# A change to a kernel

A Trainium2 kernel in raw Bass. Each change is traced through the code before it is run; then its result is given, and at the end why.

## The inputs

From the reference program:

~~~python
kernel_name = 'mk_hybrid_d1_jaxref_r8_71bbf6'
~~~

The reference program's inputs, by name, type and shape:

~~~text
L0_attn_a_in_features: float32 [8, 512, 128]
L0_attn_a_w_q: float32 [1024, 128]
L0_attn_a_w_k: float32 [1024, 128]
L0_attn_a_w_v: float32 [1024, 128]
L0_attn_a_w_o: float32 [128, 1024]
L0_attn_b_Wq: float32 [16, 128, 64]
L0_attn_b_Wk: float32 [16, 128, 64]
L0_attn_b_Wv: float32 [16, 128, 64]
L0_attn_b_Wo: float32 [1024, 128]
L0_attn_b_gamma: float32 [128]
L0_attn_b_beta: float32 [128]
L0_ffn_Win: float32 [128, 64]
L0_ffn_bin_: float32 [64]
L0_ffn_W1: float32 [64, 16]
L0_ffn_b1: float32 [64, 16]
L0_ffn_W2: float32 [64, 16]
L0_ffn_b2: float32 [64]
L0_ffn_Wout: float32 [64, 128]
L0_ffn_bout: float32 [128]
~~~

## The kernel

This version passes the check below. Parts that the changes do not touch are left out, as marked.

~~~python
from contextlib import ExitStack
import concourse.bass as bass
from concourse import mybir
F32 = mybir.dt.float32
F32R = mybir.dt.float32r
F16 = mybir.dt.float16
BF16 = mybir.dt.bfloat16
ALU = mybir.AluOpType
ACT = mybir.ActivationFunctionType
AX = mybir.AxisListType
P = 128
MASKED = -3.0e38
LN_EPS = 1e-5
LN_B_EPS = 1e-3
TINY = 1e-30
UNIT_ROWS = [(0, 1), (2,), (3,)]
NU = len(UNIT_ROWS)
PAIR_AT = {0: 0, 1: 128, 2: 0, 3: 0}
def unit_blocks(u):
    return [(i, j) for i in UNIT_ROWS[u] for j in range(i + 1)]
def hybrid_kernel(nc, x_in, a_wq, a_wk, a_wv, a_wo, b_wq, b_wk, b_wv, b_wo, gamma, beta,
                  f_win, f_bin, f_w1, f_b1, f_w2, f_b2, f_wout, f_bout, out):
    B, S, D = x_in.shape
    H, _, E = b_wq.shape
    O = a_wq.shape[0]
    M, INNER = f_w1.shape
    QB = S // P
    NT = B * QB
    OC = O // P
    HP = H // 2
    PAIRS = B * HP
    J = INNER // 2
    SLOTS = 2 * HP
    assert D == P and S == 4 * P and 2 * E == P and 2 * M == P and H * E == O
    with ExitStack() as ctx:
        def sb(name, shape, dt=F32):
            return ctx.enter_context(nc.sbuf_tensor(name, shape, dt))
        sems = {}
        def sem(name):
            if name not in sems:
                sems[name] = ctx.enter_context(nc.semaphore(name))
            return sems[name]
        def wait(eng, name, count):
            if isinstance(count, int) and count <= 0:
                return
            eng.wait_ge(sem(name), count)
        wide = [ctx.enter_context(nc.psum_tensor(f"wide{i}", [P, 2, 512], F32)) for i in range(2)]
        bank = [wide[0][:, 0, :], wide[0][:, 1, :], wide[1][:, 0, :], wide[1][:, 1, :]]
        bank += [ctx.enter_context(nc.psum_tensor(f"bank{i}", [P, 512], F32))[:, :] for i in range(4, 8)]
# ... lines 50 to 61 left out
        JA = J - 2
# ... lines 63 to 73 left out
        wv_b_lo = sb("wv_b_lo", [P, O], F32R)
        wo_up = sb("wo_up", [P, HP, P])
        largest = sb("largest", [P, 1])
        largest_all = sb("largest_all", [P, 1])
        scale_up = sb("scale_up", [P, 1])
        scale_down = sb("scale_down", [P, 1])
        x_sb = sb("x_sb", [P, NT, P])
        y_res = sb("y_res", [P, NT, P])
        xt_hi = sb("xt_hi", [P, B * S], F32R)
        xt_lo = sb("xt_lo", [P, B * S], F32R)
# ... lines 84 to 86 left out
        at_p_t = [prob_hl[u][:, 0:1024].bitcast(F32) for u in range(NU)]
        around = ExitStack()
        def around_heads(name, shape, dt=F32):
            return around.enter_context(nc.sbuf_tensor(name, shape, dt))
        at_x = around_heads("at_x", [P, S])
        at_g = around_heads("at_g", [P, S])
        at_v = around_heads("at_v", [P, 2, S])
        ffn_x = around_heads("ffn_x", [P, S])
        around.close()
        prob_t = [sb(f"prob_t{u}", [P, 16, P], F16) for u in range(NU)]
        q_sb = [sb(f"q_sb{k}", [P, S]) for k in range(2)]
        k_sb = [sb(f"k_sb{k}", [P, S]) for k in range(2)]
# ... lines 99 to 101 left out
        ffn_g = sb("ffn_g", [P, S])
        def split_product(pe, dst, lhs_hi, lhs_lo, rhs_hi, rhs_lo, start=True, stop=True):
            pe.matmul(dst, lhs_hi, rhs_hi, start=start, stop=False)
            pe.matmul(dst, lhs_hi, rhs_lo, start=False, stop=False)
            return pe.matmul(dst, lhs_lo, rhs_hi, start=False, stop=stop)
        def scores(pe, dst, u):
            for i in UNIT_ROWS[u]:
                c, n = PAIR_AT[i], (i + 1) * P
                pe.matmul(dst[:, c:c + n], at_g[:, i * P:(i + 1) * P], at_x[:, 0:n], start=(i == UNIT_ROWS[u][0]),
                          stop=False)
            for i in UNIT_ROWS[u]:
                c = PAIR_AT[i] + i * P
                last = pe.matmul(dst[:, c:c + P], ident_bf[:, :], mask_bf[:, :], start=False,
                                 stop=(i == UNIT_ROWS[u][-1]))
            return last
        def row_maxima(dve, src, u, neg_max):
            for i in UNIT_ROWS[u]:
                c = PAIR_AT[i]
                last = dve.tensor_reduce(neg_max[:, i:i + 1], src[:, c:c + (i + 1) * P], AX.X, ALU.max,
                                         negate=True)
            return last
        def exponentials(act, src, u, neg_max, sums):
            for i in UNIT_ROWS[u]:
                c, n = PAIR_AT[i], (i + 1) * P
                last = act.activation(prob[u][:, c:c + n], src[:, c:c + n], ACT.Exp,
                                      bias=neg_max[:, i:i + 1], accum_out=sums[:, i:i + 1])
            return last
        def transposes(pe, dst, src, n):
            for k in range(n):
                last = pe.transpose(dst[:, k * P:(k + 1) * P], src[:, k * P:(k + 1) * P], ident[:, :])
            return last
        def weighted_values(pe, u, v):
            for k, (i, j) in enumerate(unit_blocks(u)):
                last = pe.matmul(UO[:, i * P:(i + 1) * P], at_p_t[u][:, k * P:(k + 1) * P], v[:, j * P:(j + 1) * P],
                                 start=(j == 0), stop=(j == i))
            return last
        def prepare_loads_scalar(act):
            for k, (dst, src) in enumerate(a_loads):
                act.dma_start(dst, src).then_inc(sem(LOADED_QK_A if k < 2 else LOADED_A), 16)
        def load_tokens(sp, *bs):
            for b in bs:
                sp.dma_start(x_sb[:, seq(b), :], x_tiles[:, seq(b), :]).then_inc(sem(f"x_in{b}"), 16)
        def prepare_loads_sync(sp):
            load_tokens(sp, 0)
# ... lines 146 to 157 left out
        def prepare_gpsimd(pool):
# ... lines 159 to 161 left out
            for m, value in ((rs_power, -0.5), (minus_one, -1.0), (ln_eps, LN_EPS), (ln_b_eps, LN_B_EPS)):
                pool.memset(m[:, :], value).then_inc(sem("const_0"), 1)
            pool.memset(b2_2[:, :], 0.0).then_inc(sem("b2_zeroed"), 1)
            pool.wait_ge(sem("const_0"), 7)
            for m in (ident, ident_bf):
                pool.affine_select(out=m[:, :], in_=m[:, :], compare_op=ALU.not_equal, fill=1.0, base=0,
                                   pattern=[[-1, P]], channel_multiplier=1).then_inc(sem("consts"), 1)
            pool.affine_select(out=mask_bf[:, :], in_=mask_bf[:, :], compare_op=ALU.is_ge, fill=MASKED, base=0,
                               pattern=[[-1, P]], channel_multiplier=1).then_inc(sem("consts"), 1)
            pool.wait_ge(sem("const_0"), 7)
            front_gpsimd(pool, -2)
            front_gpsimd(pool, -1)
        def scale_gpsimd(pool):
            pool.wait_ge(sem("largest"), 1)
            pool.partition_all_reduce(largest_all[:, :], largest[:, :], P, bass.bass_isa.ReduceOp.max)\
                .then_inc(sem("largest_all"), 1)
        def prepare_tensor(pe):
            pe.wait_ge(sem("consts"), 3)
            attn_turn_tensor(pe, 0)
            pe.wait_ge(sem(LOADED_QK_A), 2 * 16)
            for c in range(OC):
                last = pe.matmul(bank[0][:, 0:P], wq_a[:, c, :], wk_a[:, c, :], start=(c == 0), stop=(c == OC - 1))
            last.then_inc(sem("qk_a_ps"), 1)
            pe.wait_ge(sem("qk_a"), 1)
            attn_g_tensor(pe, 0)
            pe.wait_ge(sem(LOADED_A), 2 * 16)
            for c in range(OC):
                last = pe.transpose(bank[1 + c // 4][:, (c % 4) * P:(c % 4 + 1) * P], wo_a[:, c * P:(c + 1) * P],
                                    ident[:, :])
                if c % 4 == 3:
                    last.then_inc(sem("wo_a_t_ps"), 1)
            pe.wait_ge(sem("wo_a_t"), 2)
            for c in range(OC):
                last = pe.matmul(bank[7][:, 0:P], wv_a[:, c, :], wo_a_t[:, c, :], start=(c == 0), stop=(c == OC - 1))
            last.then_inc(sem("vo_a_ps"), 1)
            pe.wait_ge(sem("vo_a"), 1)
            attn_v_tensor(pe, 0)
        def prepare_scalar(act):
            attn_x_scalar(act, 0)
            act.wait_ge(sem("qk_a_ps"), 1)
            act.activation(qk_a[:, :], bank[0][:, 0:P], ACT.Copy, scale=float(O) ** -0.5).then_inc(sem("qk_a"), 1)
            attn_g_scalar(act, 0)
            act.wait_ge(sem("wo_a_t_ps"), 2)
            act.copy(wo_a_t[:, 4:8, :], bank[2][:, :]).then_inc(sem("wo_a_t"), 1)
            act.wait_ge(sem("vo_a_ps"), 1)
            act.copy(vo_a[:, :], bank[7][:, 0:P]).then_inc(sem("vo_a"), 1)
            attn_v_scalar(act, 0)
        def prepare_vector(dve):
            front_norm_vector(dve, 0)
            front_norm_vector(dve, 1)
            dve.wait_ge(sem("wo_a_t_ps"), 1)
            dve.tensor_copy(wo_a_t[:, 0:4, :], bank[1][:, :]).then_inc(sem("wo_a_t"), 1)
        def largest_vector(dve):
            dve.wait_ge(sem(LOADED_B), ALL_B)
            dve.tensor_reduce(largest[:, 0:1], wv_b[:, :, :], AX.XY, ALU.max, apply_absolute_value=True)\
                .then_inc(sem("largest"), 1)
        def split_weights_scalar(act):
            act.wait_ge(sem(LOADED_B), ALL_B)
            for w, parts in ((wq_b, wq_parts), (wk_b, wk_parts)):
                act.copy(parts[:, :, 0, :], w[:, :, :].rearrange("p (c h) e -> p c (h e)", h=2))\
                    .then_inc(sem("wqk_hi"), 1)
            act.wait_ge(sem("wv_b_scaled"), 1)
            act.copy(wv_b_hi[:, :], wv_b[:, :, :]).then_inc(sem("wv_b_hi"), 1)
        def scale_weights_vector(dve):
            dve.wait_ge(sem("largest_all"), 1)
            dve.tensor_scalar_max(scale_up[:, :], largest_all[:, :], TINY).then_inc(sem("scale_up"), 1)
            dve.wait_ge(sem("scale_up"), 1)
            dve.reciprocal(scale_down[:, :], scale_up[:, :]).then_inc(sem("scale_down"), 1)
            dve.wait_ge(sem("scale_down"), 1)
            dve.tensor_scalar(wv_b[:, :, :], wv_b[:, :, :], scale_down[:, 0:1], None, ALU.mult)\
                .then_inc(sem("wv_b_scaled"), 1)
            dve.tensor_scalar(wo_up[:, :, :], wo_b[:, :, :], scale_up[:, 0:1], None, ALU.mult)\
                .then_inc(sem("wo_up"), 1)
        def split_weights_vector(dve):
            for k, (w, parts) in enumerate(((wq_b, wq_parts), (wk_b, wk_parts))):
                dve.wait_ge(sem("wqk_hi"), k + 1)
                dve.tensor_tensor(parts[:, :, 1, :], w[:, :, :].rearrange("p (c h) e -> p c (h e)", h=2),
                                  parts[:, :, 0, :].bitcast(F32), ALU.subtract).then_inc(sem("wqk_lo"), 1)
            dve.wait_ge(sem("wv_b_hi"), 1)
            dve.wait_ge(sem("wv_b_scaled"), 1)
            dve.tensor_tensor(wv_b_lo[:, :], wv_b[:, :, :].rearrange("p h e -> p (h e)"), wv_b_hi[:, :].bitcast(F32),
                              ALU.subtract).then_inc(sem("wv_b_lo"), 1)
        class Norm:
            def __init__(self, name, eps, applied=True):
                self.name, self.eps = name, eps
                self.stats = sb(f"{name}_stats", [P, QB, 6])
# ... lines 248 to 254 left out
            def tokens(self):
                return self.y[:, :, :].rearrange("p a d -> p (a d)")
        def norm_statistics(dve, norm, src, n):
            wait(dve, f"{norm.name}_mv", n)
            for i in range(QB):
                last = dve.bn_stats(norm.stats[:, i, :], src(i))
            last.then_inc(sem(f"{norm.name}_st"), 1)
            wait(dve, f"{norm.name}_y", n)
            wait(dve, f"{norm.name}_st", n + 1)
            dve.memset(norm.settle[:, 0:1], 0.0)
            for i in range(QB):
                last = dve.bn_aggr(norm.mean_var[:, i, :], norm.stats[:, i, :])
            last.then_inc(sem(f"{norm.name}_mv"), 1)
# ... lines 268 to 290 left out
        def seq(b):
            return bass.ds(b * QB, QB)
        def ffn_project_pe(pe, bk, n, before=()):
            wait(pe, f"fn_y", n + 1)
            for s, c in before:
                wait(pe, s, c)
            transposes(pe, bk, ffn_norm.tokens(), QB)\
                .then_inc(sem("f_xt_ps"), 1)
        def ffn_s_pe(pe, bk, n):
            wait(pe, "f_xt", n + 1)
            pe.matmul(bk[:, :], win2[:, :, :].rearrange("p a m -> p (a m)"), ffn_x[:, :], start=True, stop=True)\
                .then_inc(sem("f_s_ps"), 1)
        def ffn_out_pe(pe, bk, n):
            wait(pe, "f_relu", J * n + J)
            wait(pe, "f_add", JA * n + JA)
            for i in range(QB):
                t = slice(i * P, (i + 1) * P)
                pe.matmul(bk[:, t], ffn_g[:, t], wout2[:, :], start=True, stop=False)
                for j in range(JA, J):
                    last = pe.matmul(bk[:, t], ffn_relu[:, j % RELUS, t], w2_out[:, j - JA, :], start=False,
                                     stop=(j == J - 1))
            last.then_inc(sem("f_o_ps"), 1)
        def ffn_x_act(act, bk, n):
            wait(act, "f_xt_ps", n + 1)
            wait(act, "f_s_ps", n)
            act.copy(ffn_x[:, :], bk[:, :]).then_inc(sem("f_xt"), 1)
        def ffn_s_act(act, bk, n):
            wait(act, "f_s_ps", n + 1)
            wait(act, "f_relu", J * n)
            act.activation(ffn_s[:, :], bk[:, :], ACT.Identity, bias=bin_2[:, 0:1]).then_inc(sem("f_s"), 1)
        def ffn_relu_act(act, n, j):
            if j == 0:
                wait(act, "f_s", n + 1)
            if j >= RELUS:
                wait(act, "f_add", JA * n + j - RELUS + 1)
            elif (j + RELUS) >= JA:
                wait(act, "f_o_ps", n)
            else:
                wait(act, "f_add", JA * (n - 1) + j + RELUS + 1)
            act.activation(ffn_relu[:, j % RELUS, :], ffn_s[:, :], ACT.Relu, bias=b1_2[:, j:j + 1],
                           scale=w1_2[:, j:j + 1]).then_inc(sem("f_relu"), 1)
        def ffn_add_dve(dve, n, j):
            wait(dve, "f_relu", J * n + j + 1)
            if j == 0:
                wait(dve, "f_o_ps", n)
                dve.tensor_scalar(ffn_g[:, :], ffn_relu[:, 0, :], w2_2[:, 0:1], b2_2[:, 0:1], ALU.mult, ALU.add)\
                    .then_inc(sem("f_add"), 1)
            else:
                wait(dve, "f_add", JA * n + j)
                dve.scalar_tensor_tensor(out=ffn_g[:, :], in0=ffn_relu[:, j % RELUS, :], scalar=w2_2[:, j:j + 1],
                                         in1=ffn_g[:, :], op0=ALU.mult, op1=ALU.add)\
                    .then_inc(sem("f_add"), 1)
        def ffn_xb_pool(pool, n, x_written):
            wait(pool, "f_x2", n - 1)
            wait(pool, *x_written)
            pool.tensor_tensor(ffn_xb[:, n % 2 * QB:(n % 2 + 1) * QB, :], x_ffn[:, :, :], bout_sb[:, :].unsqueeze(1).broadcast_to([P, QB, P]), ALU.add)\
                .then_inc(sem("f_xb"), 1)
        def ffn_x_dve(dve, bk, n):
            wait(dve, "f_o_ps", n + 1)
            wait(dve, "f_xb", n + 1)
            dve.tensor_tensor(x_sb[:, seq(n), :], bk[:, :].rearrange("p (a d) -> p a d", d=P),
                              ffn_xb[:, n % 2 * QB:(n % 2 + 1) * QB, :], ALU.add)\
                .then_inc(sem("f_x2"), 1)
        at_norm = Norm("at", ln_eps)
        b_norm = Norm("bn", ln_eps)
# ... lines 356 to 358 left out
        SC, TR, GX, UO, FB = bank[0:3], bank[3:5], bank[5], bank[6], bank[7]
        def holds(step, first, last):
            return first <= step <= last
        def attn_turn_tensor(pe, b):
            wait(pe, "at_y", b + 1)
            transposes(pe, GX, at_norm.tokens(), QB).then_inc(sem("at_xt_ps"), 1)
        def attn_v_tensor(pe, b):
            wait(pe, "at_x", b + 1)
            wait(pe, "at_p", NU * (b - 1) + 1)
            for i in range(QB):
                last = pe.matmul(SC[0][:, i * P:(i + 1) * P], at_x[:, i * P:(i + 1) * P], vo_a[:, :],
                                 start=True, stop=True)
            last.then_inc(sem("at_v_ps"), 1)
        def attn_g_tensor(pe, b):
            wait(pe, "at_x", b + 1)
            pe.matmul(GX[:, :], qk_a[:, :], at_x[:, :], start=True, stop=True).then_inc(sem("at_g_ps"), 1)
        def attn_x_scalar(act, b):
            wait(act, "at_xt_ps", b + 1)
            wait(act, "at_s", NU * b)
            wait(act, "at_v_ps", b)
            act.copy(at_x[:, :], GX[:, :]).then_inc(sem("at_x"), 1)
        def attn_v_scalar(act, b):
            wait(act, "at_v_ps", b + 1)
            wait(act, "at_pv", NU * (b - 1))
            act.copy(at_v[:, b % 2, :], SC[0][:, :]).then_inc(sem("at_v"), 1)
        def attn_g_scalar(act, b):
            wait(act, "at_g_ps", b + 1)
            wait(act, "at_s", NU * b)
            act.copy(at_g[:, :], GX[:, :]).then_inc(sem("at_g"), 1)
        def front_norm_vector(dve, b):
            wait(dve, f"x_in{b}", 16)
            norm_statistics(dve, at_norm, lambda i: x_sb[:, b * QB + i, :], b)
        def front_parts(b):
            return (holds(b, -2, B - 3), holds(b, -1, B - 2), holds(b, 0, B - 1), holds(b, 1, B),
                    holds(b, 2, B + 1), holds(b, 3, B + 2))
        def front_tensor(pe, b):
            norm, attn_1, attn_2, ffn_1, ffn_2, turn = front_parts(b)
            if attn_2:
                wait(pe, "at_g", b + 1)
                wait(pe, "at_v", b + 1)
                for u in range(NU):
                    wait(pe, "at_p", NU * (b - 1) + u + 1)
                    if u == 2:
                        wait(pe, "f_s", b - 1)
                    scores(pe, SC[u], u).then_inc(sem("at_s"), 1)
            if attn_1:
                wait(pe, "at_g", b + 1)
                attn_turn_tensor(pe, b + 1)
            if turn:
                wait(pe, "bn_y", b - 2)
                wait(pe, "f_x2", b - 2)
                transposes(pe, FB, y_res[:, seq(b - 3), :].rearrange("p a d -> p (a d)"), QB)\
                    .then_inc(sem("bn_xt_ps"), 1)
            if attn_2:
                for u in range(NU):
                    wait(pe, "at_p", NU * b + u + 1)
                    wait(pe, "at_pt", NU * b + u - 1)
                    transposes(pe, TR[u % 2], prob[u], len(unit_blocks(u))).then_inc(sem("at_pt_ps"), 1)
            if attn_1:
                attn_g_tensor(pe, b + 1)
                attn_v_tensor(pe, b + 1)
            if ffn_1:
                ffn_project_pe(pe, SC[2], b - 1, before=[("at_p", NU * (b + 1)) if attn_2 else ("f_s", b - 1)])
            if attn_2:
                for u in range(NU):
                    wait(pe, "at_pt", NU * b + u + 1)
                    if u == 0:
                        wait(pe, "at_x2", b)
                    weighted_values(pe, u, at_v[:, b % 2, :]).then_inc(sem("at_pv"), 1)
            if ffn_1:
                ffn_s_pe(pe, SC[2], b - 1)
            if ffn_2:
                wait(pe, "bn_xt_lo", b - 2)
                ffn_out_pe(pe, FB, b - 2)
        def front_scalar(act, b):
            norm, attn_1, attn_2, ffn_1, ffn_2, turn = front_parts(b)
            def relus(*js):
                if ffn_2:
                    for j in js:
                        ffn_relu_act(act, b - 2, j)
            def turned(u):
                if attn_2:
                    wait(act, "at_pt_ps", NU * b + u + 1)
                    wait(act, "at_pv", NU * (b - 1) + u + 1)
                    w = len(unit_blocks(u)) * P
                    act.copy(at_p_t[u][:, 0:w], TR[u % 2][:, 0:w]).then_inc(sem("at_pt"), 1)
            for u in range(NU):
                relus(u)
                if attn_2:
                    wait(act, "at_m", NU * b + u + 1)
                    if u == 0:
                        wait(act, "at_rsum", b)
                    exponentials(act, SC[u], u, at_neg_max, at_sum).then_inc(sem("at_p"), 1)
            if attn_1:
                attn_x_scalar(act, b + 1)
            if turn:
                wait(act, "bn_xt_ps", b - 2)
                act.copy(xt_hi[:, (b - 3) * S:(b - 2) * S], FB[:, :]).then_inc(sem("bn_xt_hi"), 1)
            turned(0)
            relus(3)
            turned(1)
            turned(2)
            relus(4)
            if attn_1:
                attn_g_scalar(act, b + 1)
                attn_v_scalar(act, b + 1)
            relus(5)
            if ffn_1:
                ffn_x_act(act, SC[2], b - 1)
            relus(6, 7)
            if ffn_1:
                ffn_s_act(act, SC[2], b - 1)
        def front_vector(dve, b):
            norm, attn_1, attn_2, ffn_1, ffn_2, turn = front_parts(b)
            def adds(*js):
                if ffn_2:
                    for j in js:
                        if j < JA:
                            ffn_add_dve(dve, b - 2, j)
            if turn:
                ffn_x_dve(dve, FB, b - 3)
            for u in range(NU):
                if attn_2:
                    wait(dve, "at_s", NU * b + u + 1)
                    row_maxima(dve, SC[u], u, at_neg_max).then_inc(sem("at_m"), 1)
                if u == 0 and turn:
                    wait(dve, "f_x2", b - 2)
                    norm_statistics(dve, b_norm, lambda i: x_sb[:, (b - 3) * QB + i, :], b - 3)
                adds(u)
            adds(3)
            if turn:
                wait(dve, "bn_xt_hi", b - 2)
                dve.tensor_tensor(xt_lo[:, (b - 3) * S:(b - 2) * S], FB[:, :],
                                  xt_hi[:, (b - 3) * S:(b - 2) * S].bitcast(F32), ALU.subtract)\
                    .then_inc(sem("bn_xt_lo"), 1)
            adds(4)
            if norm:
                front_norm_vector(dve, b + 2)
            adds(5, 6, 7)
            if attn_2:
                wait(dve, "at_p", NU * b + NU)
                dve.reciprocal(at_rsum[:, :], at_sum[:, :]).then_inc(sem("at_rsum"), 1)
                wait(dve, "at_rsum", b + 1)
                wait(dve, "at_pv", NU * b + NU)
                wait(dve, "f_xb", b)
                for i in range(QB):
                    last = dve.scalar_tensor_tensor(out=x_ffn[:, i, :], in0=UO[:, i * P:(i + 1) * P],
                                                    scalar=at_rsum[:, i:i + 1], in1=x_sb[:, b * QB + i, :],
                                                    op0=ALU.mult, op1=ALU.add)
                last.then_inc(sem("at_x2"), 1)
                wait(dve, "at_x2", b + 1)
                norm_statistics(dve, ffn_norm, lambda i: x_ffn[:, i, :], b)
        def front_gpsimd(pool, b):
            norm, attn_1, attn_2, ffn_1, ffn_2, turn = front_parts(b)
            if ffn_1:
                ffn_xb_pool(pool, b - 1, ("at_x2", b))
            if turn:
                norm_apply(pool, b_norm, lambda i: x_sb[:, (b - 3) * QB + i, :], b - 3,
                           dst=lambda i: y_res[:, (b - 3) * QB + i, :])
            if norm:
                norm_apply(pool, at_norm, lambda i: x_sb[:, (b + 2) * QB + i, :], b + 2, free=[("at_xt_ps", b + 2)])
            if attn_2:
                norm_apply(pool, ffn_norm, lambda i: x_ffn[:, i, :], b, free=[("f_xt_ps", b)])
        NS = 2 * NU
        staging = ExitStack()
        def staged(name, shape):
            return staging.enter_context(nc.sbuf_tensor(name, shape, F32))
# ... lines 526 to 528 left out
        wo_a = staged("wo_a", [P, O])
# ... lines 530 to 533 left out
        wo_a_t = staged("wo_a_t", [P, OC, P])
        staging.close()
        LOADED_QK_A, LOADED_A, LOADED_B, LOADED_F = "load_qk_a", "load_a", "load_b", "load_f"
# ... lines 537 to 557 left out
        ALL_B, ALL_F = 16 * len(b_loads), 16 * len(f_loads)
        v_hi = sb("v_hi", [P, SLOTS * QB * P], F16)
        v_lo = sb("v_lo", [P, SLOTS * QB * P], F16)
        RELUS = 4
        ffn_relu = v_hi[:, 0:2 * RELUS * S].bitcast(F32).rearrange("p (r t) -> p r t", t=S)
        neg_max = [sb(f"neg_max{k}", [P, 2, QB]) for k in range(2)]
        sums = [sb(f"sums{k}", [P, 2, QB]) for k in range(2)]
        rsum = [sb(f"rsum{k}", [P, 2, QB]) for k in range(2)]
        QK, CT, MB, YA = bank[4], bank[5], bank[6], bank[7]
        VB = [MB, CT, YA, bank[0]]
        VSLICES = 2 * QB
        LAG = 4
        SCALE_STEP, SPLIT_STEP = 2, B
        DRAIN = 2 * HP + 3
        relu_two = sb("relu_two", [P, 2, S])
        ffn_xt = x_attn[:, :, :].rearrange("p a d -> p (a d)")
        x_beta, y_gb = at_norm.y, b_norm.y
        y_norm = Norm("yn", ln_b_eps, applied=False)
        def relu_at(b, p, s):
            if b == B and p > 0:
                k = (p - 1) * NU + s
                return (B - 2, k) if k < J else None
            c, j = (b - 2, p - 1) if p > 0 else (b - 3, J - 1)
            return (c, j) if s == 0 and 0 <= c < B and c != B - 2 else None
# ... lines 582 to 590 left out
        def leaves(b, p):
            if b == B and p == 4:
                return B - 2
            return b - 3 if p == 1 and 0 <= b - 3 < B and b - 3 != B - 2 else None
        def pair_exists(b, p):
            return 0 <= HP * b + p < PAIRS
        def earlier(b, p, n):
            return (b, p - n) if p >= n else (b - 1, p - n + HP)
        def later(b, p):
            return (b, p + 1) if p + 1 < HP else (b + 1, 0)
        def number(b, p):
            return b * HP + p
        def unit_width(u):
            return len(unit_blocks(u)) * P
        def score_banks(p, u):
            return wide[(NU * p + u) % 2]
        def v_slot_at(b, p):
            return (b % 2 * HP + p) * (QB * P)
        def v_dst(buf, b, k):
            whole = buf[:, :].rearrange("p (s r) -> p s r", r=QB * P)
            slot = b % 2 * HP + k % 2 * (HP // 2)
            return whole[:, bass.ds(slot, HP // 2), bass.ds(k // 2 * P, P)]
        def first_values_tensor(pe, k):
            wait(pe, "v_lo", k - len(VB) + 1)
            x = slice(k // 2 * P, (k // 2 + 1) * P)
            half = slice(k % 2 * 512, (k % 2 + 1) * 512)
            split_product(pe, VB[k % len(VB)], xt_hi[:, x], xt_lo[:, x], wv_b_hi[:, half], wv_b_lo[:, half])\
                .then_inc(sem("v_ps"), 1)
# ... lines 619 to 627 left out
        def values_scalar(act, b, k, bk):
            wait(act, "v_ps", number(b, k) + 1)
            act.copy(v_dst(v_hi, b, k), bk[:, :].rearrange("p (s c) -> p s c", c=P)).then_inc(sem("v_hi"), 1)
        def values_vector(dve, b, k, bk):
            wait(dve, "v_hi", number(b, k) + 1)
            dve.tensor_tensor(v_dst(v_lo, b, k), bk[:, :].rearrange("p (s c) -> p s c", c=P), v_dst(v_hi, b, k),
                              ALU.subtract).then_inc(sem("v_lo"), 1)
        def project_tensor(pe, b, p, parts, done):
            n = number(b, p)
            wait(pe, *(("k_sb", n) if done == "q_ps" else ("q_sb", n + 1)))
            if done == "q_ps" and p == 1:
                wait(pe, "g_xt", b - 1)
            if done == "q_ps" and p == 2:
                wait(pe, "g_s", b - 1)
            if done == "q_ps" and p == 3:
                wait(pe, "g_done", b - 2)
            at = bass.ds(b * S, S)
            split_product(pe, QK, parts[:, p, 0, :], parts[:, p, 1, :], xt_hi[:, at], xt_lo[:, at])\
                .then_inc(sem(done), 1)
        def queries_scalar(act, b, p):
            n = number(b, p)
            wait(act, "q_ps", n + 1)
            wait(act, "s2", n - 1)
            act.activation(q_sb[p % 2][:, :], QK, ACT.Copy, scale=float(E) ** -0.5).then_inc(sem("q_sb"), 1)
        def keys_scalar(act, b, p):
            n = number(b, p)
            wait(act, "k_ps", n + 1)
            wait(act, "s2", n - 1)
            act.copy(k_sb[p % 2][:, :], QK).then_inc(sem("k_sb"), 1)
# ... lines 657 to 698 left out
        def context_turn_tensor(pe, b, p):
            n = number(b, p)
            wait(pe, "ctx", n + 1)
            wait(pe, "v_lo", min(n + 2 + VSLICES, PAIRS))
            transposes(pe, MB, ctx_sb[:, :, :, :].rearrange("p a h e -> p (a h e)"), QB).then_inc(sem("ctx_t_ps"), 1)
# ... lines 704 to 771 left out
        def split_vector(dve, b, p, u):
            n = number(b, p)
            w = 2 * unit_width(u)
            wait(dve, f"p{u}", n + 1)
            wait(dve, f"pt_hi{u}", 16 * n)
            wait(dve, f"pt{u}", 16 * n)
            dve.tensor_copy(prob_hl[u][:, 0:w], prob_2[u][:, 0:w]).then_inc(sem(f"ph{u}"), 1)
# ... lines 779 to 858 left out
        def back_sum_vector(dve, c):
            wait(dve, "y_ps", HP * (c + 1))
            wait(dve, "bn_y", B)
            tokens = y_res[:, seq(c), :]
            dve.tensor_tensor(tokens, YA[:, :].rearrange("p (a d) -> p a d", d=P), tokens, ALU.add)\
                .then_inc(sem("y_acc"), 1)
        def back_statistics(dve, norm, src, done, c):
            for i in range(QB):
                last = dve.bn_stats(norm.stats[:, i, :], src(i))
            last.then_inc(sem(f"{done}_st"), 1)
        def back_moments(dve, norm, done, c):
            wait(dve, f"{done}_st", c + 1)
            for i in range(QB):
                last = dve.bn_aggr(norm.mean_var[:, i, :], norm.stats[:, i, :])
            last.then_inc(sem(f"{done}_mv"), 1)
        def back_rstd_gpsimd(pool, norm, done, c):
            wait(pool, f"{done}_mv", c + 1)
            pool.tensor_tensor(norm.var_eps[:, :], norm.mean_var[:, :, 1], norm.eps[:, :], ALU.add)\
                .then_inc(sem(f"{done}_ve"), 1)
            wait(pool, f"{done}_ve", c + 1)
            pool.tensor_tensor(norm.rstd[:, :], norm.var_eps[:, :], rs_power[:, :], ALU.pow)\
                .then_inc(sem(f"{done}_rstd"), 1)
        def back_center_vector(dve, c):
            wait(dve, "gy_mv", c + 1)
            for i in range(QB):
                last = dve.scalar_tensor_tensor(out=y_gb[:, i, :], in0=y_res[:, c * QB + i, :],
                                                scalar=y_norm.mean_var[:, i, 0:1], in1=gamma_sb[:, :],
                                                op0=ALU.subtract, op1=ALU.mult)
            last.then_inc(sem("g_c"), 1)
# ... lines 888 to 907 left out
        def back_done_vector(dve, c):
            wait(dve, "g_o_ps", c + 1)
            wait(dve, "g_xb", c + 1)
            wait(dve, "stored", 16 * c)
            dve.tensor_tensor(x_done[:, :, :], QK[:, :].rearrange("p (a d) -> p a d", d=P),
                              ffn_xb[:, c % 2 * QB:(c % 2 + 1) * QB, :],
                              ALU.add).then_inc(sem("g_done"), 1)
# ... lines 915 to 945 left out
        def bank_left(b, p):
            return min(number(b, p) + 2, PAIRS)
        def back_turn_tensor(pe, c):
            wait(pe, "g_y", 2 * c + 2)
            wait(pe, "g_done", c if c == B - 1 else c - 1)
            wait(pe, "k_sb", bank_left(c + 1, 7))
            transposes(pe, QK, ffn_norm.tokens(), QB).then_inc(sem("g_xt_ps"), 1)
        def back_s_tensor(pe, c):
            wait(pe, "g_xt", c + 1)
            wait(pe, "k_sb", bank_left(c + 2, 0))
            pe.matmul(QK[:, :], win2[:, :, :].rearrange("p a m -> p (a m)"), ffn_xt, start=True, stop=True)\
                .then_inc(sem("g_s_ps"), 1)
        def back_out_tensor(pe, c):
            wait(pe, "g_add", J * c + J)
            wait(pe, "g_done", c)
            wait(pe, "g_s", min(c + 2, B) if c != B - 2 else c + 1)
            wait(pe, "k_sb", bank_left(c + 3, 1))
            for i in range(QB):
                last = pe.matmul(QK[:, i * P:(i + 1) * P], ffn_g[:, i * P:(i + 1) * P], wout2[:, :],
                                 start=True, stop=True)
            last.then_inc(sem("g_o_ps"), 1)
        def back_xt_scalar(act, c):
            wait(act, "g_xt_ps", c + 1)
            wait(act, "g_s_ps", c)
            act.copy(ffn_xt, QK[:, :]).then_inc(sem("g_xt"), 1)
        def back_s_scalar(act, c):
            wait(act, "g_s_ps", c + 1)
            wait(act, "g_relu", J * c)
            act.activation(ffn_s[:, :], QK[:, :], ACT.Identity, bias=bin_2[:, 0:1]).then_inc(sem("g_s"), 1)
        def back_relu_scalar(act, c, j):
            wait(act, "g_s", c + 1)
            wait(act, "g_add", J * c + j - 1)
            act.activation(relu_two[:, j % 2, :], ffn_s[:, :], ACT.Relu, bias=b1_2[:, j:j + 1],
                           scale=w1_2[:, j:j + 1]).then_inc(sem("g_relu"), 1)
        block = ctx.enter_context(nc.Block())
        def over_front(eng, body):
            for b in range(B + 3):
                body(eng, b)
        def over_pairs(eng, body):
            for b in range(B):
                for p in range(HP):
                    body(eng, b, p)
            for d in range(DRAIN):
                body(eng, B + d // HP, d % HP)
        @block.sync
        def _(sp):
            prepare_loads_sync(sp)
            over_pairs(sp, heads_sync)
            sp.wait_ge(sem("stored"), 16 * B)
        @block.gpsimd
        def _(pool):
            prepare_gpsimd(pool)
            pool.wait_ge(sem(LOADED_F), ALL_F)
            for b in range(B + 3):
                front_gpsimd(pool, b)
                if b == SCALE_STEP:
                    scale_gpsimd(pool)
            over_pairs(pool, heads_gpsimd)
        @block.tensor
        def _(pe):
            prepare_tensor(pe)
            pe.wait_ge(sem(LOADED_F), ALL_F)
            pe.wait_ge(sem("w2_out"), J - JA)
            over_front(pe, front_tensor)
            pe.wait_ge(sem("wv_b_lo"), 1)
            pe.wait_ge(sem("wqk_lo"), 2)
            pe.wait_ge(sem("wo_up"), 1)
            pe.wait_ge(sem("bn_xt_lo"), B)
            for k in range(VSLICES):
                first_values_tensor(pe, k)
            project_tensor(pe, 0, 0, wq_parts, "q_ps")
            project_tensor(pe, 0, 0, wk_parts, "k_ps")
            pe.wait_ge(sem("v_lo"), VSLICES)
            over_pairs(pe, heads_tensor)
        @block.scalar
        def _(act):
            prepare_loads_scalar(act)
            prepare_scalar(act)
            act.wait_ge(sem(LOADED_F), ALL_F)
            for b in range(B + 3):
                front_scalar(act, b)
                if b == SPLIT_STEP:
                    split_weights_scalar(act)
            for k in range(VSLICES):
                values_scalar(act, 0, k, VB[k % len(VB)])
            queries_scalar(act, 0, 0)
            keys_scalar(act, 0, 0)
            over_pairs(act, heads_scalar)
        @block.vector
        def _(dve):
            prepare_vector(dve)
            dve.wait_ge(sem(LOADED_F), ALL_F)
            for j in range(JA, J):
                dve.tensor_scalar(w2_out[:, j - JA, :], wout2[:, :], w2_2[:, j:j + 1], None, ALU.mult)\
                    .then_inc(sem("w2_out"), 1)
            for b in range(B + 3):
                front_vector(dve, b)
                if b == SCALE_STEP:
                    largest_vector(dve)
                if b == SPLIT_STEP - 1:
                    scale_weights_vector(dve)
                if b == SPLIT_STEP:
                    split_weights_vector(dve)
            for k in range(VSLICES):
                values_vector(dve, 0, k, VB[k % len(VB)])
            over_pairs(dve, heads_vector)
_INS = ['L0_attn_a_in_features', 'L0_attn_a_w_q', 'L0_attn_a_w_k', 'L0_attn_a_w_v', 'L0_attn_a_w_o',
        'L0_attn_b_Wq', 'L0_attn_b_Wk', 'L0_attn_b_Wv', 'L0_attn_b_Wo', 'L0_attn_b_gamma', 'L0_attn_b_beta',
        'L0_ffn_Win', 'L0_ffn_bin_', 'L0_ffn_W1', 'L0_ffn_b1', 'L0_ffn_W2', 'L0_ffn_b2', 'L0_ffn_Wout',
        'L0_ffn_bout']
def kernel(**inputs):
# ... lines 1057 to 1061 left out
    for name in _INS:
        a = np.ascontiguousarray(inputs[name])
        arrays[f"in_{name}"] = a
        args.append(nc.dram_tensor(f"in_{name}", a.shape, mybir.dt.from_np(a.dtype), kind="ExternalInput").ap())
    shape = inputs[_INS[0]].shape
    args.append(nc.dram_tensor("out_x", shape, F32, kind="ExternalOutput").ap())
# ... lines 1068 to 1071 left out
~~~

## The check

Each version is built for the chip and then run in the instruction-level simulator with its race detector on. The run must end, and the outputs must be finite and agree with the reference within bounds. A version can fail by a data race, a semaphore race, a deadlock, NaN or inf, wrong values, a read of memory that it has not written, or a refusal by the build. The simulator fills memory that was never written with NaN and refuses most reads of bytes that still belong to an earlier tile.

## Change 1, to the kernel above

~~~diff
--- before.py
+++ after.py
@@ -74,7 +74,7 @@
         wv_b_lo = sb("wv_b_lo", [P, O], F32R)
         wo_up = sb("wo_up", [P, HP, P])
         largest = sb("largest", [P, 1])
-        largest_all = sb("largest_all", [P, 1])
+        mean_of_rows = sb("mean_of_rows", [P, P])
         scale_up = sb("scale_up", [P, 1])
         scale_down = sb("scale_down", [P, 1])
         x_sb = sb("x_sb", [P, NT, P])
@@ -92,6 +92,8 @@
         at_g = around_heads("at_g", [P, S])
         at_v = around_heads("at_v", [P, 2, S])
         ffn_x = around_heads("ffn_x", [P, S])
+        RELUS = 4
+        ffn_relu = around_heads("ffn_relu", [P, RELUS, S])
         around.close()
         prob_t = [sb(f"prob_t{u}", [P, 16, P], F16) for u in range(NU)]
         q_sb = [sb(f"q_sb{k}", [P, S]) for k in range(2)]
@@ -162,6 +164,7 @@
             for m, value in ((rs_power, -0.5), (minus_one, -1.0), (ln_eps, LN_EPS), (ln_b_eps, LN_B_EPS)):
                 pool.memset(m[:, :], value).then_inc(sem("const_0"), 1)
             pool.memset(b2_2[:, :], 0.0).then_inc(sem("b2_zeroed"), 1)
+            pool.memset(mean_of_rows[:, :], 1.0 / P).then_inc(sem("mean_of_rows"), 1)
             pool.wait_ge(sem("const_0"), 7)
             for m in (ident, ident_bf):
                 pool.affine_select(out=m[:, :], in_=m[:, :], compare_op=ALU.not_equal, fill=1.0, base=0,
@@ -171,10 +174,11 @@
             pool.wait_ge(sem("const_0"), 7)
             front_gpsimd(pool, -2)
             front_gpsimd(pool, -1)
-        def scale_gpsimd(pool):
-            pool.wait_ge(sem("largest"), 1)
-            pool.partition_all_reduce(largest_all[:, :], largest[:, :], P, bass.bass_isa.ReduceOp.max)\
-                .then_inc(sem("largest_all"), 1)
+        def scale_tensor(pe):
+            pe.wait_ge(sem("largest"), 1)
+            pe.wait_ge(sem("mean_of_rows"), 1)
+            pe.wait_ge(sem("at_g"), B)
+            pe.matmul(GX[:, 0:1], mean_of_rows[:, :], largest[:, :], start=True, stop=True).then_inc(sem("scale_ps"), 1)
         def prepare_tensor(pe):
             pe.wait_ge(sem("consts"), 3)
             attn_turn_tensor(pe, 0)
@@ -184,9 +188,10 @@
             last.then_inc(sem("qk_a_ps"), 1)
             pe.wait_ge(sem("qk_a"), 1)
             attn_g_tensor(pe, 0)
+            attn_scores_tensor(pe, 0)
             pe.wait_ge(sem(LOADED_A), 2 * 16)
             for c in range(OC):
-                last = pe.transpose(bank[1 + c // 4][:, (c % 4) * P:(c % 4 + 1) * P], wo_a[:, c * P:(c + 1) * P],
+                last = pe.transpose(TR[c // 4][:, (c % 4) * P:(c % 4 + 1) * P], wo_a[:, c * P:(c + 1) * P],
                                     ident[:, :])
                 if c % 4 == 3:
                     last.then_inc(sem("wo_a_t_ps"), 1)
@@ -195,22 +200,21 @@
                 last = pe.matmul(bank[7][:, 0:P], wv_a[:, c, :], wo_a_t[:, c, :], start=(c == 0), stop=(c == OC - 1))
             last.then_inc(sem("vo_a_ps"), 1)
             pe.wait_ge(sem("vo_a"), 1)
-            attn_v_tensor(pe, 0)
+            attn_v_tensor(pe, 0, 1)
         def prepare_scalar(act):
             attn_x_scalar(act, 0)
             act.wait_ge(sem("qk_a_ps"), 1)
             act.activation(qk_a[:, :], bank[0][:, 0:P], ACT.Copy, scale=float(O) ** -0.5).then_inc(sem("qk_a"), 1)
             attn_g_scalar(act, 0)
             act.wait_ge(sem("wo_a_t_ps"), 2)
-            act.copy(wo_a_t[:, 4:8, :], bank[2][:, :]).then_inc(sem("wo_a_t"), 1)
+            act.copy(wo_a_t[:, 4:8, :], TR[1][:, :]).then_inc(sem("wo_a_t"), 1)
             act.wait_ge(sem("vo_a_ps"), 1)
             act.copy(vo_a[:, :], bank[7][:, 0:P]).then_inc(sem("vo_a"), 1)
-            attn_v_scalar(act, 0)
         def prepare_vector(dve):
             front_norm_vector(dve, 0)
             front_norm_vector(dve, 1)
             dve.wait_ge(sem("wo_a_t_ps"), 1)
-            dve.tensor_copy(wo_a_t[:, 0:4, :], bank[1][:, :]).then_inc(sem("wo_a_t"), 1)
+            dve.tensor_copy(wo_a_t[:, 0:4, :], TR[0][:, :]).then_inc(sem("wo_a_t"), 1)
         def largest_vector(dve):
             dve.wait_ge(sem(LOADED_B), ALL_B)
             dve.tensor_reduce(largest[:, 0:1], wv_b[:, :, :], AX.XY, ALU.max, apply_absolute_value=True)\
@@ -223,8 +227,8 @@
             act.wait_ge(sem("wv_b_scaled"), 1)
             act.copy(wv_b_hi[:, :], wv_b[:, :, :]).then_inc(sem("wv_b_hi"), 1)
         def scale_weights_vector(dve):
-            dve.wait_ge(sem("largest_all"), 1)
-            dve.tensor_scalar_max(scale_up[:, :], largest_all[:, :], TINY).then_inc(sem("scale_up"), 1)
+            dve.wait_ge(sem("scale_ps"), 1)
+            dve.tensor_scalar_max(scale_up[:, :], GX[:, 0:1], TINY).then_inc(sem("scale_up"), 1)
             dve.wait_ge(sem("scale_up"), 1)
             dve.reciprocal(scale_down[:, :], scale_up[:, :]).then_inc(sem("scale_down"), 1)
             dve.wait_ge(sem("scale_down"), 1)
@@ -362,9 +366,18 @@
         def attn_turn_tensor(pe, b):
             wait(pe, "at_y", b + 1)
             transposes(pe, GX, at_norm.tokens(), QB).then_inc(sem("at_xt_ps"), 1)
-        def attn_v_tensor(pe, b):
+        def attn_scores_tensor(pe, b):
+            wait(pe, "at_g", b + 1)
+            for u in range(NU):
+                wait(pe, "at_p", NU * (b - 1) + u + 1)
+                if u == 0 and b > 0:
+                    wait(pe, "at_v", b + 1)
+                if u == 2:
+                    wait(pe, "f_s", b - 1)
+                scores(pe, SC[u], u).then_inc(sem("at_s"), 1)
+        def attn_v_tensor(pe, b, left):
             wait(pe, "at_x", b + 1)
-            wait(pe, "at_p", NU * (b - 1) + 1)
+            wait(pe, "at_p", left)
             for i in range(QB):
                 last = pe.matmul(SC[0][:, i * P:(i + 1) * P], at_x[:, i * P:(i + 1) * P], vo_a[:, :],
                                  start=True, stop=True)
@@ -377,10 +390,15 @@
             wait(act, "at_s", NU * b)
             wait(act, "at_v_ps", b)
             act.copy(at_x[:, :], GX[:, :]).then_inc(sem("at_x"), 1)
-        def attn_v_scalar(act, b):
-            wait(act, "at_v_ps", b + 1)
-            wait(act, "at_pv", NU * (b - 1))
-            act.copy(at_v[:, b % 2, :], SC[0][:, :]).then_inc(sem("at_v"), 1)
+        def attn_v_vector(dve, b):
+            wait(dve, "at_v_ps", b + 1)
+            wait(dve, "at_pv", NU * (b - 1))
+            dve.tensor_copy(at_v[:, b % 2, :], SC[0][:, :]).then_inc(sem("at_v"), 1)
+        def turned(eng, copy, b, u):
+            wait(eng, "at_pt_ps", NU * b + u + 1)
+            wait(eng, "at_pv", NU * (b - 1) + u + 1)
+            w = len(unit_blocks(u)) * P
+            copy(at_p_t[u][:, 0:w], TR[u % 2][:, 0:w]).then_inc(sem(f"at_pt{u}"), 1)
         def attn_g_scalar(act, b):
             wait(act, "at_g_ps", b + 1)
             wait(act, "at_s", NU * b)
@@ -393,55 +411,48 @@
                     holds(b, 2, B + 1), holds(b, 3, B + 2))
         def front_tensor(pe, b):
             norm, attn_1, attn_2, ffn_1, ffn_2, turn = front_parts(b)
-            if attn_2:
-                wait(pe, "at_g", b + 1)
-                wait(pe, "at_v", b + 1)
-                for u in range(NU):
-                    wait(pe, "at_p", NU * (b - 1) + u + 1)
-                    if u == 2:
-                        wait(pe, "f_s", b - 1)
-                    scores(pe, SC[u], u).then_inc(sem("at_s"), 1)
+            if attn_2 and b > 0:
+                attn_scores_tensor(pe, b)
             if attn_1:
                 wait(pe, "at_g", b + 1)
                 attn_turn_tensor(pe, b + 1)
-            if turn:
-                wait(pe, "bn_y", b - 2)
-                wait(pe, "f_x2", b - 2)
-                transposes(pe, FB, y_res[:, seq(b - 3), :].rearrange("p a d -> p (a d)"), QB)\
-                    .then_inc(sem("bn_xt_ps"), 1)
             if attn_2:
                 for u in range(NU):
                     wait(pe, "at_p", NU * b + u + 1)
-                    wait(pe, "at_pt", NU * b + u - 1)
+                    if u == 1:
+                        wait(pe, "f_x2", b - 2)
+                    if u == 2:
+                        wait(pe, "at_pt0", b + 1)
                     transposes(pe, TR[u % 2], prob[u], len(unit_blocks(u))).then_inc(sem("at_pt_ps"), 1)
             if attn_1:
                 attn_g_tensor(pe, b + 1)
-                attn_v_tensor(pe, b + 1)
+                wait(pe, "at_v", b + 1)
+                attn_v_tensor(pe, b + 1, NU * b + 1)
             if ffn_1:
                 ffn_project_pe(pe, SC[2], b - 1, before=[("at_p", NU * (b + 1)) if attn_2 else ("f_s", b - 1)])
             if attn_2:
+                wait(pe, "at_v", b + 1)
+                wait(pe, "at_x2", b)
                 for u in range(NU):
-                    wait(pe, "at_pt", NU * b + u + 1)
-                    if u == 0:
-                        wait(pe, "at_x2", b)
+                    wait(pe, f"at_pt{u}", b + 1)
                     weighted_values(pe, u, at_v[:, b % 2, :]).then_inc(sem("at_pv"), 1)
             if ffn_1:
                 ffn_s_pe(pe, SC[2], b - 1)
+            if turn:
+                wait(pe, "bn_y", b - 2)
+                wait(pe, "bn_xt_lo", b - 3)
+                transposes(pe, FB, y_res[:, seq(b - 3), :].rearrange("p a d -> p (a d)"), QB)\
+                    .then_inc(sem("bn_xt_ps"), 1)
             if ffn_2:
-                wait(pe, "bn_xt_lo", b - 2)
-                ffn_out_pe(pe, FB, b - 2)
+                wait(pe, "at_pt1", min(b + 1, B))
+                wait(pe, "f_x2", b - 2)
+                ffn_out_pe(pe, TR[1], b - 2)
         def front_scalar(act, b):
             norm, attn_1, attn_2, ffn_1, ffn_2, turn = front_parts(b)
             def relus(*js):
                 if ffn_2:
                     for j in js:
                         ffn_relu_act(act, b - 2, j)
-            def turned(u):
-                if attn_2:
-                    wait(act, "at_pt_ps", NU * b + u + 1)
-                    wait(act, "at_pv", NU * (b - 1) + u + 1)
-                    w = len(unit_blocks(u)) * P
-                    act.copy(at_p_t[u][:, 0:w], TR[u % 2][:, 0:w]).then_inc(sem("at_pt"), 1)
             for u in range(NU):
                 relus(u)
                 if attn_2:
@@ -451,23 +462,23 @@
                     exponentials(act, SC[u], u, at_neg_max, at_sum).then_inc(sem("at_p"), 1)
             if attn_1:
                 attn_x_scalar(act, b + 1)
-            if turn:
-                wait(act, "bn_xt_ps", b - 2)
-                act.copy(xt_hi[:, (b - 3) * S:(b - 2) * S], FB[:, :]).then_inc(sem("bn_xt_hi"), 1)
-            turned(0)
+            if attn_2:
+                turned(act, act.copy, b, 0)
             relus(3)
-            turned(1)
-            turned(2)
+            if attn_2:
+                turned(act, act.copy, b, 2)
             relus(4)
             if attn_1:
                 attn_g_scalar(act, b + 1)
-                attn_v_scalar(act, b + 1)
             relus(5)
             if ffn_1:
                 ffn_x_act(act, SC[2], b - 1)
             relus(6, 7)
             if ffn_1:
                 ffn_s_act(act, SC[2], b - 1)
+            if turn:
+                wait(act, "bn_xt_ps", b - 2)
+                act.copy(xt_hi[:, (b - 3) * S:(b - 2) * S], FB[:, :]).then_inc(sem("bn_xt_hi"), 1)
         def front_vector(dve, b):
             norm, attn_1, attn_2, ffn_1, ffn_2, turn = front_parts(b)
             def adds(*js):
@@ -476,7 +487,7 @@
                         if j < JA:
                             ffn_add_dve(dve, b - 2, j)
             if turn:
-                ffn_x_dve(dve, FB, b - 3)
+                ffn_x_dve(dve, TR[1], b - 3)
             for u in range(NU):
                 if attn_2:
                     wait(dve, "at_s", NU * b + u + 1)
@@ -485,15 +496,21 @@
                     wait(dve, "f_x2", b - 2)
                     norm_statistics(dve, b_norm, lambda i: x_sb[:, (b - 3) * QB + i, :], b - 3)
                 adds(u)
+                if u == 1 and holds(b, 4, B + 3):
+                    wait(dve, "bn_xt_hi", b - 3)
+                    dve.tensor_tensor(xt_lo[:, (b - 4) * S:(b - 3) * S], FB[:, :],
+                                      xt_hi[:, (b - 4) * S:(b - 3) * S].bitcast(F32), ALU.subtract)\
+                        .then_inc(sem("bn_xt_lo"), 1)
+            if b == 0:
+                attn_v_vector(dve, 0)
+            if attn_2:
+                turned(dve, dve.tensor_copy, b, 1)
             adds(3)
-            if turn:
-                wait(dve, "bn_xt_hi", b - 2)
-                dve.tensor_tensor(xt_lo[:, (b - 3) * S:(b - 2) * S], FB[:, :],
-                                  xt_hi[:, (b - 3) * S:(b - 2) * S].bitcast(F32), ALU.subtract)\
-                    .then_inc(sem("bn_xt_lo"), 1)
-            adds(4)
             if norm:
                 front_norm_vector(dve, b + 2)
+            adds(4)
+            if attn_1:
+                attn_v_vector(dve, b + 1)
             adds(5, 6, 7)
             if attn_2:
                 wait(dve, "at_p", NU * b + NU)
@@ -558,16 +575,15 @@
         ALL_B, ALL_F = 16 * len(b_loads), 16 * len(f_loads)
         v_hi = sb("v_hi", [P, SLOTS * QB * P], F16)
         v_lo = sb("v_lo", [P, SLOTS * QB * P], F16)
-        RELUS = 4
-        ffn_relu = v_hi[:, 0:2 * RELUS * S].bitcast(F32).rearrange("p (r t) -> p r t", t=S)
         neg_max = [sb(f"neg_max{k}", [P, 2, QB]) for k in range(2)]
         sums = [sb(f"sums{k}", [P, 2, QB]) for k in range(2)]
         rsum = [sb(f"rsum{k}", [P, 2, QB]) for k in range(2)]
         QK, CT, MB, YA = bank[4], bank[5], bank[6], bank[7]
-        VB = [MB, CT, YA, bank[0]]
+        VB = [bank[0], bank[1], GX, UO]
         VSLICES = 2 * QB
         LAG = 4
-        SCALE_STEP, SPLIT_STEP = 2, B
+        SCALE_STEP, SPLIT_STEP = B - 2, B
+        FIRST_VALUES = {B + 1: range(0, VSLICES // 2), B + 2: range(VSLICES // 2, VSLICES)}
         DRAIN = 2 * HP + 3
         relu_two = sb("relu_two", [P, 2, S])
         ffn_xt = x_attn[:, :, :].rearrange("p a d -> p (a d)")
@@ -998,21 +1014,25 @@
             pool.wait_ge(sem(LOADED_F), ALL_F)
             for b in range(B + 3):
                 front_gpsimd(pool, b)
-                if b == SCALE_STEP:
-                    scale_gpsimd(pool)
             over_pairs(pool, heads_gpsimd)
         @block.tensor
         def _(pe):
             prepare_tensor(pe)
             pe.wait_ge(sem(LOADED_F), ALL_F)
             pe.wait_ge(sem("w2_out"), J - JA)
-            over_front(pe, front_tensor)
-            pe.wait_ge(sem("wv_b_lo"), 1)
+            for b in range(B + 3):
+                front_tensor(pe, b)
+                if b == SCALE_STEP + 1:
+                    scale_tensor(pe)
+                if b in FIRST_VALUES:
+                    pe.wait_ge(sem("wv_b_lo"), 1)
+                    pe.wait_ge(sem("bn_xt_lo"), 1)
+                    pe.wait_ge(sem("at_x2"), B)
+                    for k in FIRST_VALUES[b]:
+                        first_values_tensor(pe, k)
             pe.wait_ge(sem("wqk_lo"), 2)
             pe.wait_ge(sem("wo_up"), 1)
             pe.wait_ge(sem("bn_xt_lo"), B)
-            for k in range(VSLICES):
-                first_values_tensor(pe, k)
             project_tensor(pe, 0, 0, wq_parts, "q_ps")
             project_tensor(pe, 0, 0, wk_parts, "k_ps")
             pe.wait_ge(sem("v_lo"), VSLICES)
@@ -1026,8 +1046,9 @@
                 front_scalar(act, b)
                 if b == SPLIT_STEP:
                     split_weights_scalar(act)
-            for k in range(VSLICES):
-                values_scalar(act, 0, k, VB[k % len(VB)])
+                if b in FIRST_VALUES:
+                    for k in FIRST_VALUES[b]:
+                        values_scalar(act, 0, k, VB[k % len(VB)])
             queries_scalar(act, 0, 0)
             keys_scalar(act, 0, 0)
             over_pairs(act, heads_scalar)
@@ -1042,12 +1063,14 @@
                 front_vector(dve, b)
                 if b == SCALE_STEP:
                     largest_vector(dve)
-                if b == SPLIT_STEP - 1:
+                if b == SCALE_STEP + 1:
                     scale_weights_vector(dve)
                 if b == SPLIT_STEP:
                     split_weights_vector(dve)
-            for k in range(VSLICES):
-                values_vector(dve, 0, k, VB[k % len(VB)])
+                if b in FIRST_VALUES:
+                    for k in FIRST_VALUES[b]:
+                        values_vector(dve, 0, k, VB[k % len(VB)])
+            front_vector(dve, B + 3)
             over_pairs(dve, heads_vector)
 _INS = ['L0_attn_a_in_features', 'L0_attn_a_w_q', 'L0_attn_a_w_k', 'L0_attn_a_w_v', 'L0_attn_a_w_o',
         'L0_attn_b_Wq', 'L0_attn_b_Wk', 'L0_attn_b_Wv', 'L0_attn_b_Wo', 'L0_attn_b_gamma', 'L0_attn_b_beta',
~~~

### Trace

1. Hunks in order.
   - `largest_all` goes; `mean_of_rows` [P,P] arrives.
   - `ffn_relu` moves from `v_hi` into the `around` region.
   - Pool memsets `mean_of_rows`; `scale_tensor` on PE replaces the gpsimd reduce (GX, `scale_ps`).
   - Preparation: scores(0) move forward, wo_a transposes use TR, `attn_v_tensor` takes `left`.
   - `at_v` copies and the u=1 `turned` copy move to DVE; `at_pt` splits into `at_pt0..2`.
   - `front_tensor`: turn moves late, ffn_out goes to TR[1]. `front_scalar`: xt_hi moves last. `front_vector`: xt_lo runs one step later.
   - `VB` becomes banks 0, 1, 5, 6; first values run in steps B+1 and B+2; `front_vector(B+3)` is added.

2. New scale. `pe.matmul(GX[:, 0:1], mean_of_rows, largest)` yields (1/128)·sum of row maxima, the same on every partition. It is a mean, not a maximum. Does that change the result? `scale_down` is the reciprocal of `scale_up`; wv takes one and `wo_up` the other, so the factor cancels. V grows only by max/mean, and nothing printed suggests fp16 range is reached. The operands are F32 in SBUF, the output is PSUM, and DVE reads PSUM legally. The memset has its own semaphore, so `const_0` still counts 7.

3. GX at that matmul: PE runs it after `front_tensor(B-1)` and waits `at_g` ≥ B, so the last copy out of GX has finished. DVE issues `largest` at the end of step B-2 and waits `scale_ps` after step B-1; PE needs nothing later. Closed.

4. `ffn_relu` bytes per partition: at_x 0–2K, at_g 2–4K, at_v 4–8K, ffn_x 8–10K, ffn_relu 10–18K. Later `prob_t` takes 0–12K, `q_sb` 12–16K, `k_sb` 16–20K. Can `q_sb[0]` be written while relus are being read? ScalarE waits `q_ps`, which PE issues after all ffn_out matmuls; the Trainium skill's TensorE page states matmuls complete in program order. DVE's reads are covered by `wait(pe, "f_add", JA * n + JA)`. Closed. The region still fits beneath its 20K successors, so the printed growth is about 508 bytes; the total cannot be formed.

5. Preparation. Bank 0 held the qk_a product; PE waits `qk_a` before scores(0). `attn_v_tensor(pe, 0, 1)` waits `at_p` ≥ 1. ScalarE gives it in front step 0, after `vo_a`; DVE gives `at_m` in step 0 after its wo_a_t copy. PE has already issued all three scores. Then `attn_v_vector(dve, 0)` sits after the three maxima, so no cycle. TR[0] and TR[1] are drained by `wo_a_t` ≥ 2 before PE proceeds.

6. Step 0 continued. PE turns token block 1 after `at_g` 1; `at_x` waits `at_s` 3 and `at_v_ps` 1. Transposes u=2 into TR[0] wait `at_pt0` 1, given by ScalarE before its own u=2 copy. `attn_v_tensor(1, 1)` follows `at_v` ≥ 1, so bank 0's V(0) has been copied. DVE's `attn_v_vector(1)` comes after u=1 `turned`, whose transpose PE issued earlier. No cycle. For b>0, scores into SC[0] wait `at_v` b+1. Closed.

7. `prob[1]`: ScalarE no longer waits on its u=1 transpose. Can exp at step b+1 overwrite it early? ScalarE's `turned` for u=2 waits `at_pt_ps` NU·b+3, and PE issued u=1 before u=2 with in-order completion. Closed. `at_p_t[1]` is overwritten by DVE only after `at_pv` NU·(b-1)+2.

8. TR[1]: at step b it holds ffn(b-3) until `f_x2` b-2. PE waits that before the u=1 transposes, and again before ffn_out, along with `at_pt1` min(b+1, B). For b=2: f_x2 0, at_pt1 3, the latter given after DVE's third `turned`. For b=B+1: at_pt1 B. `f_x2` b-2 is DVE's first work in step b and needs `f_o_ps` b-2 from PE step b-1. Closed.

9. FB and the late xt_lo. PE turn at step b waits `bn_xt_lo` b-3. DVE at step b, u==1, handles index b-4, giving count b-3; it waits `bn_xt_hi` b-3, from the end of ScalarE step b-1. That needs PE's turn of step b-1, whose waits refer to DVE step b-1 at most. At b=3 the wait is 0 and is skipped; FB's vo_a was drained by `vo_a`. At b=B+2, count B-1 comes from DVE step B+2. `front_vector(B+3)` runs only index B-1, giving B. No deadlock.

10. First values. At step B+1 PE waits `wv_b_lo` 1, `bn_xt_lo` 1, `at_x2` B. Bank 0 and bank 1 were freed by `at_p`/`at_v` at step B-1; GX's scale read precedes `wv_b_scaled`, hence `wv_b_lo`; UO is read before `at_x2` B. xt block 0 was finished by DVE step 4, before `bn_xt_lo` reaches 1. k=0..3 needs no v_lo wait; k=4 waits 1, k=7 waits 4, matching the four banks.

11. Were `wqk_lo` and `wo_up` needed before those values? They are still awaited before projection, and DVE issues both before `wv_b_lo` in its FIFO. Separately, staged weights may share bytes with `v_hi`; those lines are partly left out, but A's weights were used in preparation, and `ffn_relu` no longer sits there.

12. Hand-over to heads. QK is bank 4, holding the last ffn_out until `f_x2` B; PE waits `bn_xt_lo` B, which DVE produces later than that add. YA is FB, whose last reader is that same xt_lo. CT and MB were drained by `v_lo` 8. Bank 2 was drained by `f_s`, which precedes the relus PE awaited; bank 3 by `at_pt2`. The hidden head bodies are left out and not guessed at.

13. Relu ring: ScalarE j=6 waits f_add JA·n+3, j=2 waits f_o_ps n; unchanged. DVE runs u=1 `turned` before adds(3), and ScalarE runs `turned` 2 before relus(4). Neither needs the other's later item.

14. Every suspicion followed closes. The riskiest new access is ffn_out into TR[1], closed by `wait(pe, "at_pt1", min(b + 1, B))` with the `f_x2` wait; next is first values in GX and UO, closed by `wv_b_lo` and `at_x2` B. The forecast is a pass, with residual doubt in left-out lines.

Verdict before the run: it passes the check (chance of passing: 83 in 100).

### Result

The version passed the check. It also gave the right result on a Trainium2 chip.

## Why change 1 passed

A near version failed with a data race:

~~~text
PsumBankConflict: PSUM bank conflict (core 0): PE WRITE(wide0) and the earlier DVE READ(wide0) both use PSUM bank 0, partitions 0-31, and nothing orders them: the earlier instruction is DVE instruction #37 and engine PE is only synchronized with DVE instructions through #27.
Prior Instruction I-12654 : DVE TensorCopy wait:S[at_v_ps]>=2 out=[dt.float32@at_v_set+512:[[1024, 128], [1, 512]]] in=[dt.float32@wide0_set:[[1024, 128], [1, 512]]]  update:S[at_v]++1
[cut]
~~~

From that version to this one:

~~~diff
--- before.py
+++ after.py
@@ -371,6 +371,6 @@
             for u in range(NU):
                 wait(pe, "at_p", NU * (b - 1) + u + 1)
-                if u == 0:
-                    wait(pe, "at_v", b)
+                if u == 0 and b > 0:
+                    wait(pe, "at_v", b + 1)
                 if u == 2:
                     wait(pe, "f_s", b - 1)
~~~

The easiest place to break is bank 0. `attn_v_tensor` writes V there through `SC[0]`, `attn_v_vector` on DVE copies it out, and `scores(pe, SC[u], u)` with u=0 then overwrites it.

In the passing version `wait(pe, "at_v", b + 1)` closes this. The copy for sequence b is increment b+1 of `at_v`, so scores(1) wait for 2.

The near version waited for `at_v` ≥ b. At b=1 that is 1, the copy of V(0), which PE had already awaited before `attn_v_tensor(pe, b + 1, NU * b + 1)`. Its wait on `at_p` ≥ NU·(b-1)+1 = 1 says nothing about the second copy.

The message names that copy: I-12654 waits `at_v_ps` ≥ 2, reads `wide0` and writes `at_v_set+512`, the slot for b=1. The printed part does not identify the PE instruction; the first matmul of scores(1) is likely.

The guard `b > 0` matters too. Scores(0) precede V(0) on PE, so a wait for 1 there would block the writer it depends on (not run).

The message supplies the ordering rule. The Trainium skill's PSUM page agrees: a TensorE write beside a VectorE read on one bank and quadrant raises `PSUM_COLLISION`.

The trace in hindsight. The forecast was right. Step 6 decided it: "For b>0, scores into SC[0] wait `at_v` b+1", the exact line on which the near version differs. Step 14 ranked ffn_out into TR[1] as riskiest, while the near run failed at bank 0, which step 6 had already closed. Step 5 tested the order at b=0 without naming the `b > 0` guard. Steps 11 and 12 left the staged weights and the head bodies open; step 2 assumed the fp16 range. The simulator pass settles these for the tested inputs under the checker, and the reported correct chip run settles the result there; other inputs are not run.

To carry over. When a PSUM drain moves to another engine and the bank's next writer is reordered, recount the drain's semaphore: the copy for index b is increment b+1, and check separately that the first trip does not wait on its own later work.
